# A change to a kernel

A Trainium2 kernel in raw Bass. Each change is traced through the code before it is run; then its result is given, and at the end why.

## The inputs

The reference program's inputs, by name, type and shape:

~~~text
x: float32 [16, 112, 256]
ctx_1024: float32 [16, 375, 256]
condB_tau: float32 [16]
fside_BxS2_0: float32 [16, 375]
L0_xcond_Wq: float32 [256, 256]
L0_xcond_bq: float32 [256]
L0_xcond_Wk: float32 [256, 256]
L0_xcond_bk: float32 [256]
L0_xcond_Wv: float32 [256, 256]
L0_xcond_bv: float32 [256]
L0_xcond_Wo: float32 [256, 256]
L0_xcond_bo: float32 [256]
L0_ffn_router_w: float32 [64, 256]
L0_ffn_e_bias: float32 [64]
L0_ffn_Wg: float32 [64, 256, 128]
L0_ffn_Wu: float32 [64, 256, 128]
L0_ffn_Wd: float32 [64, 128, 256]
L0_ffn_SWg: float32 [256, 256]
L0_ffn_SWu: float32 [256, 256]
L0_ffn_SWd: float32 [256, 256]
L1_xcond_Wq: float32 [256, 256]
L1_xcond_bq: float32 [256]
L1_xcond_Wk: float32 [256, 256]
L1_xcond_bk: float32 [256]
L1_xcond_Wv: float32 [256, 256]
L1_xcond_bv: float32 [256]
L1_xcond_Wo: float32 [256, 256]
L1_xcond_bo: float32 [256]
L1_ffn_Wg: float32 [8, 256]
L1_ffn_W1: float32 [8, 704, 256]
L1_ffn_W2: float32 [8, 256, 704]
L1_ffn_W3: float32 [8, 704, 256]
~~~

## The kernel

This version passes the check below. Parts that the changes do not touch are left out, as marked.

~~~python
from contextlib import ExitStack
import numpy as np
import concourse.bass as bass
import concourse.mybir as mybir
F32 = mybir.dt.float32
I32 = mybir.dt.int32
SP, PE, DVE, ACTE, POOL = mybir.EngineType.SP, mybir.EngineType.PE, mybir.EngineType.DVE, mybir.EngineType.Activation, mybir.EngineType.Pool
ALU = mybir.AluOpType
ACT = mybir.ActivationFunctionType
AX = mybir.AxisListType
P = 128
B, Q, S, D = 16, 112, 375, 256
# ... lines 13 to 24 left out
WIDE = D + 2
class Layer:
    def __init__(self, number, experts, chosen, inner, ring, unroll, all_used):
        self.number, self.E, self.K, self.I, self.ring, self.unroll, self.all_used = number, experts, chosen, inner, ring, unroll, all_used
        self.chunks = [min(P, inner - c) for c in range(0, inner, P)]
# ... lines 30 to 32 left out
        self.turns = (self.tiles - EDGE) // unroll
        self.up = KD * inner
        self.whole = inner // P
        self.cols = 2 * self.up + len(self.chunks) * D
L0 = Layer(0, 64, 8, 128, 8, 8, False)
L1 = Layer(1, 8, 2, 704, 2, 4, True)
LAYERS = (L0, L1)
TT = 256
SURE = TB * L0.K // P // L0.unroll * L0.unroll + EDGE
ROWS_AHEAD = 3
SURE_TURNS = (TB * L0.K // P - EDGE) // L0.unroll
# ... lines 44 to 63 left out
def build(nc, a, acc):
# ... lines 65 to 68 left out
    def sem(name):
        if name not in sems:
            sems[name] = ctx.enter_context(nc.semaphore(name))
        return sems[name]
    with ctx:
# ... lines 74 to 96 left out
        shared_buf = sb("shared_buf", [P, 4 * WIDE + 4 * D + 2 * 6 * P])
        pT = shared_buf[0:KT, 0:2 * QUAD * ST * Q].rearrange("p (u f) -> p u f", u=2 * QUAD)
        xb = [shared_buf[:, 0:4 * w].rearrange("p (u d) -> p u d", u=4) for w in (D, WIDE)]
        yb = shared_buf[:, 4 * WIDE:4 * WIDE + 4 * D].rearrange("p (u d) -> p u d", u=4)
        hT = shared_buf[:, 4 * WIDE + 4 * D:].rearrange("p (u f) -> p u f", u=2)
# ... lines 102 to 106 left out
        xns_buf = sb("xns", [Q, 4 * WIDE])
        xns = xns_buf[:, 0:4 * D].rearrange("p (u d) -> p u d", u=4)
        xns1 = xns_buf[:, :].rearrange("p (u k d) -> p u k d", u=2, k=L1.K)
        ids = sb("ids", [P, 4], I32)
# ... lines 111 to 114 left out
        yg = kept[0:Q, :].rearrange("p (u k d) -> p u k d", u=2, k=L0.K)
# ... lines 116 to 127 left out
        rw = [sb(f"rw{l}", [P, KD, L.E]) for l, L in enumerate(LAYERS)]
# ... lines 129 to 160 left out
        w8 = sb("w8", [Q, B, L0.K])
# ... lines 162 to 181 left out
        slotw = sb("slotw", [1, 2, L0.turns + 1, 8])
        packedf = sb("packedf", [1, 2, L0.turns + 1])
        packed = sb("packed", [1, 2, L0.turns + 1], I32)
# ... lines 185 to 187 left out
        zrow = sb("zrow", [P, WIDE])
# ... lines 189 to 191 left out
        ringbuf = sb("ringbuf", [P, max(L.ring * L.cols for L in LAYERS)])
        ring = [ringbuf[:, 0:L.ring * L.cols].rearrange("p (r c) -> p r c", r=L.ring) for L in LAYERS]
        xs_d = [nc.dram_tensor(f"xs_d{l}", [L.E * L.region + P, w], F32, kind="Internal").ap() for l, (L, w) in enumerate(zip(LAYERS, (D, WIDE)))]
# ... lines 195 to 206 left out
        def table_values(eng, row, first, count, top):
            return nc.values_load_multi_w_load_instructions(
                tabr[0:1, row, bass.ds(first, count)], engines=[eng], min_val=0, max_val=top,
                skip_runtime_bounds_check_because="the table holds rows and columns in range for any routing")[1]
        def counts(eng, row, first, count, top):
            handle = {SP: nc.sync, DVE: nc.vector}[eng]
            held = []
            for k, v in enumerate(table_values(eng, row, first, count, top)):
# ... lines 215 to 218 left out
        count_registers = {SP: [nc.sync.alloc_register(f"count{k}") for k in range(4)], DVE: [nc.vector.alloc_register(f"count{k}") for k in range(4)]}
# ... lines 220 to 242 left out
        s_xns = sem("xn2_copied")
        s_dv = sem("dve_chain")
        s_gat = [[sem(f"gathered{u}_part{p}") for p in range(4)] for u in range(2)]
        s_w8, s_acc, s_add = sem("weights_in_rows"), sem("residual_out"), sem("tile_added")
        s_cmb = sem("combined")
        s_route = sem("route_tables")
        s_tabm, s_tabi, s_tabj = sem("table_rows_mm"), sem("first_tables_in"), sem("other_tables_in")
        s_yrow, s_tiles = sem("output_rows_done"), sem("tiles_read_out")
        s_yi = sem("yidx_copied")
        s_zero, s_zero0 = sem("zeros_written"), sem("region_of_expert_0_zeroed")
        s_wl = [[sem(f"w{l}_in{s}") for s in range(L.ring)] for l, L in enumerate(LAYERS)]
        s_wr = [sem(f"experts{l}_ready") for l in range(2)]
        s_xfirst = [sem(f"first_xtile_in{u}") for u in range(4)]
        s_wfirst = [sem(f"first_w1_in{s}") for s in range(L1.ring)]
        s_xl = [[sem(f"xtile{l}_in{u}") for u in range(4)] for l in range(2)]
        s_yst = [sem(f"ytile_out{u}") for u in range(4)]
        s_txt, s_txe, s_gu, s_sil, s_h, s_dn, s_ye = ([sem(f"{x}{l}") for l in range(2)] for x in (
            "xtile_T", "xtile_T_ev", "gate_up_mm", "silu_done", "h_done", "down_mm", "y_ev"))
        s_pack = sem("slots_packed")
        s_stage = [sem(f"up_weights{l}_staged") for l in range(2)]
        s_sgu, s_ssil, s_sh, s_sdn, s_sev = (sem(x) for x in ("sh_up_mm", "sh_silu", "sh_h", "sh_down_mm", "sh_ev"))
        s_held = [sem(f"held_{e}") for e in ("sync", "vector", "gpsimd")]
        SH_CREDIT, SEV_CREDIT, SDN_CREDIT, YST_CREDIT = 2, 4, 1, 16
        WKV_IN, WQ_IN, REST_IN = 3 * 16, 16, (4 * 16, 3 * 16)
# ... lines 267 to 273 stand in the diff
                       ("ROW2", 0, 0), ("XT", 1, 4), ("BO", 0, 7), ("Q", 1, 5), ("MAX2", 0, 6)))
        FULL = ((("OT", -1, 4), ("V2", 1, 5), ("XT", 2, 6), ("V0", 1, 7)),
                (("O2T", -1, 4), ("Q", 2, 5), ("OP", -1, 6), ("V1", 1, 7)),
                (("K0", 2, 5), ("RK", -2, 4), ("XT2", -1, 6)),
                (("K1", 2, 4), ("LG", -1, 5)))
        OPENING_FULL = ((("K0", 2, 5),), (("Q", 2, 5),), (("K1", 2, 5),), ()), ((("K0", 2, 5),), (("K1", 2, 5),), (("XT", 2, 5),), (("Q", 2, 5),))
        SECOND_FULL = ((("OT", -1, 4), ("V2", 1, 5), ("V0", 1, 7)),
                       (("O2T", -1, 4), ("XT", 2, 5), ("OP", -1, 6), ("V1", 1, 7)),
                       (("K0", 2, 5), ("Q", 2, 4), ("XT2", -1, 6)),
                       (("K1", 2, 4), ("LG", -1, 5)))
        CLOSING_FULL = ((FULL[0],
                         (("O2T", -1, 1), ("OP", -1, 2), ("V1", 1, 3), ("RK", -2, 1)),
                         (("K0", 2, 1), ("XT2", -1, 3)),
                         (("K1", 2, 1), ("LG", -1, 2))),
                        (FULL[0],
                         (("O2T", -1, 1), ("OP", -1, 2), ("V1", 1, 3)),
# ... lines 290 to 293 left out
        def scattered_by(l, b, u):
            return (b - u) * (8 * LAYERS[l].K) + 16 * LAYERS[l].K + (16 * L0.K * B // 2 if l else 0)
# ... lines 296 to 329 left out
        def _(sp):
# ... lines 331 to 334 left out
            def key_rows(n, u, m):
                sp.wait_ge(ev[f"K{m}"], n + 1)
# ... lines 337 to 358 left out
            def stream(L):
# ... lines 360 to 392 left out
                sp.dma_start(xs_d[L.number][L.E * L.region:, :], zrow[:, 0:WIDE if L.number else D]).then_inc(s_zero, 16)
# ... lines 394 to 401 left out
            def load_tile(l, u, row):
                sp.dma_start(xb[l][:, u, :], xs_d[l][bass.ds(row, P), :]).then_inc(s_xfirst[u] if l else s_xl[0][u], 16)
            def tiles0():
# ... lines 405 to 420 left out
                with sp.Fori(0, L.turns) as i:
# ... lines 422 to 425 left out
            def tiles1():
                L = L1
                for first, count in ((0, B - 1), (B - 1, 1)):
                    sp.wait_ge(ev["OP"], B + first + count)
                    sp.dma_start(acc[first * Q:(first + count) * Q, :].rearrange("(b q) d -> q b d", q=Q), resid[:, first:first + count, :]).then_inc(s_acc, 16)
                for s in range(L.ring):
# ... lines 432 to 440 left out
                with sp.Fori(0, L.E // L.ring - 1) as i:
                    for s in range(L.ring):
                        done = counts(SP, 3, i * L.ring + (TT // 2 + s), 1, L.tiles + 1)[0]
                        sp.wait_ge(s_dn[1], done)
                        hold(sp)
                        sp.dma_start(ring[1][:, s, :], a["we1"][bass.ds(i * L.ring + (L.ring + s), 1)].rearrange("o p f -> (o p) f")).then_inc(s_wl[1][s], 16)
# ... lines 447 to 451 left out
            def scat_count(l, n):
                return 16 * (L0.K * (n if l == 0 else B // 2) + (L1.K * n if l else 0))
# ... lines 454 to 458 left out
        def _(pe):
# ... lines 460 to 470 left out
            def attention(L):
# ... lines 472 to 556 left out
                def idle(count, dst=bank[3]):
                    for _ in range(count):
                        pe.matmul(dst[:, 0:P], ident, ident, start=True, stop=True)
                def bias_rows():
                    project(bank[7][0:Q, 0:D], lambda k: bqkv[l][:, 2, k:k + 1].to_broadcast([P, Q]), lambda k: wo[l][:, k, :]).then_inc(s_bo, 1)
                def first():
# ... lines 563 to 567 left out
                    for j, r, k in FIRST_JOBS[l]:
# ... lines 569 to 577 left out
                        elif j == "FILL":
                            for sm, v in free[k]:
                                wait(pe, sm, v)
                            idle(r, bank[k])
# ... lines 582 to 594 left out
                def body(n, b, u):
# ... lines 596 to 603 left out
                    for i in range(NQ):
# ... lines 605 to 609 left out
                        for j, r, k in jobs_of(l, b)[i]:
# ... lines 611 to 619 left out
                            elif l and r == 2 and b == B - 1 and j in IDLE_FOR:
                                wait(pe, *prev)
                                idle(IDLE_FOR[j], bank[k])
# ... lines 623 to 625 left out
                def last():
                    n = base + B - 1
                    if l:
                        idle(2)
                    job("OT", n, 1, bank[4], [] if l else [(ev["K1"], n + 3)])
                    if l:
                        idle(3)
                    job("O2T", n, 1, bank[4], [(ev["OT"], n + 1)])
                    if l:
                        idle(2)
                    job("OP", n, 1, bank[6], [(ev["O2T"], n + 1)])
                    if l:
                        idle(2)
                    if l == 0:
                        pe.wait_ge(ev["LG"], n)
                        shared_up(0, 0, (0,))
                    job("RK", n - 1, 0, bank[4], [])
                    if l:
                        idle(8)
                    else:
                        shared_up(0, 0, (1,))
                    job("XT2", n, 1, bank[6], [(ev["OP"], n + 1)])
                    if l:
                        idle(2)
                    job("LG", n, 1, bank[5], [])
                    if l == 0:
                        shared_up(0, 1)
                        shared_up(1, 0, (0,))
                    else:
# ... lines 655 to 661 stand in the diff
                        shared_up(1, 1)
                        table_rows()
                        shared_down(1)
                def table_rows():
                    pe.wait_ge(s_route, TABLES_READY[l])
                    if l == 0:
                        pe.wait_ge(s_sh, SH_CREDIT + 3)
                    for r in range(5):
                        for j in range(2):
                            first_bank = bank[TABLE_BANK[l]], (r * 2 + j) * P, P
                            dst, col, width = first_bank if r < 2 else (bank[TABLE_BANK[l] + 1], j * P, P) if r == 2 else (bank[TABLE_BANK[l] + 1], 2 * P + (r - 3) * P + j * (P // 2), P // 2)
                            last = pe.matmul(dst[0:1, col:col + width], tabc[:, r, j:j + 1], ident[:, 0:width], start=True, stop=True)
                        if r in (1, 4):
                            last.then_inc(s_tabm, 1)
                at_first = first()
                bodies(pe, L, body, last)
                return table_rows
# ... lines 679 to 688 left out
            def shared_down(i, free={}):
                pe.wait_ge(s_sh, i * 2 + (2 + SH_CREDIT))
                for k, r in enumerate(quarters(i)):
# ... lines 692 to 702 left out
            def xt(l, t, u, dst):
# ... lines 704 to 707 left out
                for k in range(KD):
                    last = pe.transpose(dst[:, k * P:(k + 1) * P], xb[l][:, u, k * P:(k + 1) * P], ident)
                last.then_inc(s_txt[l], 1)
            def experts0():
# ... lines 712 to 730 left out
                slots = table_values(PE, 1, 0, EDGE, L.ring - 1)
# ... lines 732 to 742 left out
                def turn(i):
                    first = i * L.unroll + EDGE
                    slots8 = pe.snap(word, min_val=0, max_val=8 ** L.unroll - 1)
                    for u in range(L.unroll):
                        body(first + u, u % 4, pe.snap(((slots8 >> 3 * u) & 7) * L.cols))
                        if u == 3:
                            pe.reg_load(word, packed[0:1, 0, bass.ds(i + 1, 1)])
                def turns_from(i):
                    if i < L.turns:
                        with pe.If(end > i * L.unroll + EDGE):
                            turn(i)
                            turns_from(i + 1)
                with pe.Fori(0, SURE_TURNS) as i:
                    turn(i)
                turns_from(SURE_TURNS)
            def experts1(table_rows):
                L = L1
                def columns(first, count):
                    return list(table_values(PE, 1, first, count, (L.ring - 1) * L.cols))
                def gate_up(t, u):
                    pe.wait_ge(s_txe[1], t + 1)
                    pe.wait_ge(s_stage[1], t)
                    chunks(u, staged[:, u % 2], range(2 * L.whole + 1))
                def chunks(u, weights, some):
                    for c in some:
                        dst = chunk(u, c)
                        for k in range(KD):
                            last = pe.matmul(dst, weights[:, k * 2 * L.I + c * P:k * 2 * L.I + (c + 1) * P], xT[:, u % 2, k, :], start=(k == 0), stop=(k == KD - 1))
                        if c in (7, 2 * L.whole):
                            last.then_inc(s_gu[1], 1)
                def down(t, u, col):
                    pe.wait_ge(s_h[1], t * 2 + 2)
                    wait(pe, s_ye[1], t)
                    for c in range(len(L.chunks)):
                        last = pe.matmul(bank[7][:, 0:D], hT[:, u % 2, c * P:(c + 1) * P], ringbuf[:, bass.ds(col + 2 * L.up + c * D, D)],
                                         start=(c == 0), stop=(c == len(L.chunks) - 1))
                    last.then_inc(s_dn[1], 1)
                def body(t, u, behind):
                    gate_up(t, u)
# ... lines 782 to 793 stand in the diff
                xt(1, 1, 1, bank[6])
                for u in range(1, EDGE):
                    body(u, u, col[u - 1])
                end = tiles_end(PE)
                with pe.Fori(0, L.turns) as i:
                    first = i * L.unroll + EDGE
                    with pe.If(first - 1 < end):
                        col = columns(first - 1, L.unroll)
                        for u in range(L.unroll):
                            body(first + u, u % 4, col[u])
            for l in range(2):
                pe.sem_inc(s_dn[l], 1)
            pe.sem_inc(s_sdn, SDN_CREDIT)
            attention(L0)
            experts0()
            shared()
            table_rows = attention(L1)
            experts1(table_rows)
        @block.vector
        def _(dve):
# ... lines 814 to 826 left out
            def close():
                assert chain["n"] <= SPAN, chain["n"]
                after()
                dve.sem_inc(s_dv, SPAN - chain["n"])
                start(0)
            def start(base):
                chain["base"], chain["n"], chain["last"] = base * SPAN, 0, None
# ... lines 834 to 841 left out
            dve.memset(best2[:, L1.K:8], BIG).then_inc(s_ms, 1)
# ... lines 843 to 848 left out
            dve.tensor_scalar(zrow[:, D + 1:WIDE], con[:, C_T:C_T + 1], float(TB), None, ALU.add).then_inc(s_ms, 1)
# ... lines 850 to 858 left out
            def combine(b, u, part, parts=4):
                K = L0.K
                dve.wait_ge(s_gat[u][part], (b - u) * (8 * K // parts) + 16 * K // parts)
                for k in range(K * part // parts, K * (part + 1) // parts):
                    ins = after().scalar_tensor_tensor(at(resid, b), yg[:, u, k, :], at(w8, b)[:, k:k + 1], at(resid, b), ALU.mult, ALU.add)
                    if k < K - 1:
# ... lines 865 to 867 left out
            def attention(L):
                l, E, K = L.number, L.E, L.K
# ... lines 870 to 876 left out
                def job(j, n, b, u, src):
# ... lines 878 to 895 left out
                    elif j == "RK":
                        key, p8 = keys_of(b)
                        link(after().tensor_tensor(key[:, 0:E], src[0:Q, 0:E], run[0:Q, 0:E], ALU.add))
                        after().tensor_tensor(key[:, 0:E], key[:, 0:E], sel[:, 0:E], ALU.mult)
                        link_signal(dve.tensor_tensor(run[:, 0:E], run[:, 0:E], src[:, E:2 * E], ALU.add), ev[j], n + 1)
                    elif j == "SLOT":
                        key, p8 = keys_of(b)
                        if l == 0:
                            link(after().tensor_copy(at(keys, b), key[:, 0:E]))
                        after()
                        hold(dve)
                        link(dve.max(p8[:, :], key[:, 0:E]))
                        if in_layer(b, -2):
                            dve.wait_ge(s_scat[u], scattered_by(l, b - 2, u))
                            hold(dve)
# ... lines 911 to 926 stand in the diff
                        dve.wait_ge(s_lgx, n + 1)
                        link(after().tensor_scalar(sc[:, :], sg[:, :], 1.0, None, ALU.add))
                        link(after().reciprocal(sc[:, :], sc[:, :]))
                        link(after().tensor_tensor(sfc[:, :], sc[:, :], ebias[:, :], ALU.add))
                    elif l == 0 and part == 1:
                        after()
                        hold(dve)
                        for g in range(8):
                            ins = dve.max(g8[:, g, :], sfc[:, g * 8:(g + 1) * 8])
                        link(ins)
                        link(after().tensor_tensor(gs[:, :], g8[:, :, 0], g8[:, :, 1], ALU.add))
                    elif l == 0 and part == 2:
                        after()
                        hold(dve)
                        link(dve.max(g8[:, 0, :], gs[:, :]))
# ... lines 942 to 970 left out
                    elif part == 2:
# ... lines 972 to 974 left out
                        link(after().tensor_copy(best2[:, 0:K], g8[:, 0, 0:K]))
# ... lines 976 to 984 left out
                if l == 0:
                    WORK = ((("OT", -1), ("MAX", 0), ("R0", -2), ("R1", -2)),
                            (("MAX", 0), ("OP", -1), ("MOM2", -1), ("R2", -2), ("R3", -2)),
                            (("MAX", 0), ("RK", -2), ("MOM", 3), ("R4", -2)),
                            (("MAX", 0), ("SLOT", -2), ("W80", -2), ("W81", -2)))
                else:
                    WORK = ((("OT", -1), ("MAX", 0), ("C0", 3), ("C1", 3)),
                            (("MAX", 0), ("OP", -1), ("MOM2", -1), ("R1", -2), ("R2", -2), ("LN2", -1)),
                            (("MAX", 0), ("RK", -2), ("C2", 3), ("C3", 3), ("MOM", 3)),
                            (("MAX", 0), ("SLOT", -2), ("R3", -2), ("W80", -2), ("W81", -2), ("R0", -1)))
# ... lines 995 to 998 left out
                CLOSING_WORK = ((("OT", -1), ("MAX", 0), ("R0", -2), ("R1", -2)),
                                (("R2", -2), ("R3", -2), ("OP", -1), ("MOM2", -1)),
                                (("RK", -2), ("SLOT", -2), ("R4", -2)),
                                (("W80", -2), ("W81", -2), ("R0", -1)))
                def extra(j, n, b, u, k=None):
                    if j[0] == "R" and j[1].isdigit():
                        route(int(j[1]), n)
                    elif j[0] == "C":
                        combine(b, u, int(j[1]))
                    elif j == "MOM":
                        if l == 0 and isinstance(b, int) and b < 4:
                            dve.wait_ge(*((s_x, 16) if b < 3 else (s_xnext, 16)))
                        elif l == 0:
                            dve.wait_ge(s_xrow[u], (b - u - 2) * 8)
                        moments(0, n, at(resid, b))
                    else:
                        job(j, n, b, u, bank[k] if k else None)
# ... lines 1016 to 1028 left out
                def first():
                    opening(SP_ATTN[0])
                    for b in range(3):
                        extra("MOM", base + b, b, b % 2)
# ... lines 1033 to 1036 left out
                    close()
# ... lines 1038 to 1045 left out
                def first1():
                    opening(SP_OPEN)
                    shared_products(2, 0)
                    shared_products(2, 1)
                    for part in range(2):
                        extra(f"C{part}", base, 0, 0)
                    shared_products(3, 0)
                    for part in range(2, 4):
                        extra(f"C{part}", base, 0, 0)
                    extra("MOM", base, 0, 0)
# ... lines 1056 to 1059 left out
                    for part in range(2):
                        extra(f"C{part}", base + 1, 1, 1)
                    close()
                    start(SP_OPEN + 1)
                    shared_rows(3)
                    extra("C2", base + 1, 1, 1)
                    first_maxima(0)
                    extra("C3", base + 1, 1, 1)
                    extra("MOM", base + 1, 1, 1)
                    first_maxima(1)
                    normalise(base + 1, 1)
                    close()
                    start(SP_ATTN[1])
                    first_maxima(2)
                    bias()
                    close()
                def body(n, b, u):
                    start(b + (SP_ATTN[l] + 1))
                    for i in range(NQ):
# ... lines 1079 to 1082 left out
                        for j, r in (OPENING_WORK if l and b == 0 else CLOSING_WORK if l == 0 and b == B - 1 else WORK)[i]:
# ... lines 1084 to 1086 left out
                            elif in_layer(b, r):
                                extra(j, n + r, b + r, (u + r) % 2, home.get(j))
                    close()
                def last():
                    n, b = base + B - 1, B - 1
                    start(SP_ATTN[l] + 17)
                    route_of = ("R0", "R1", "R2", "R3") if l == 0 else ("R0", "R1", "R2")
                    weights = "R4" if l == 0 else "R3"
                    if l == 0:
                        order = [("OT", 0), ("R1", -1), ("R2", -1), ("R3", -1), ("OP", 0), ("MOM2", 0), ("RK", -1), ("SLOT", -1), ("LN2", 0), ("R4", -1), ("H00", 0)]
                        order += [(j, 0) for j in route_of] + [("RK", 0), ("SLOT", 0), ("H01", 0)]
                    else:
                        order = [("OT", 0)] + [(j, -1) for j in route_of[1:]] + [("OP", 0), ("MOM2", 0), ("RK", -1), ("LN2", 0)]
                        order += [("SLOT", -1), (weights, -1), ("W80", -1), ("W81", -1)] + [(j, 0) for j in route_of] + [(weights, 0), ("RK", 0), ("SLOT", 0), ("W80", 0), ("W81", 0)]
                    for j, r in order:
                        if j[0] == "H":
                            shared_products(int(j[1]), int(j[2]))
                        else:
                            extra(j, n + r, b + r if r <= 0 else 0, (r + 1) % 2, {"OT": 4, "OP": 6, "RK": 4}.get(j))
                    close()
                    tables(L)
                    if l == 0:
# ... lines 1109 to 1126 stand in the diff
            def tables(L):
                l, E, K, R = L.number, L.E, L.K, float(L.region)
                start(SP_TAB[l])
                c = C_R1 if l else C_R0
                link(after().tensor_tensor(cnt[:, 0:E], run[:, 0:E], con[:, c:c + E], ALU.subtract))
                def whole(t):
                    link(after().tensor_scalar(t, t, 12582912.0, None, ALU.add))
                    link(after().tensor_scalar(t, t, -12582912.0, None, ALU.add))
                link(after().tensor_scalar(ntile[:, 0:E], cnt[:, 0:E], 127.0 - 63.5, 1.0 / P, ALU.add, ALU.mult))
                whole(ntile[:, 0:E])
                if L.all_used:
                    link(after().tensor_scalar(ntile[:, 0:E], ntile[:, 0:E], 1.0, None, ALU.max))
                link(after().tensor_scalar(act[:, 0:E], ntile[:, 0:E], 0.5, None, ALU.is_gt))
                body = slice(ZEROS, ZEROS + E)
                link(after().scalar_tensor_tensor(cumA[:, body], act[:, 0:E], 1024.0, ntile[:, 0:E], ALU.mult, ALU.add))
# ... lines 1142 to 1148 left out
                whole(arank[:, 0:E])
# ... lines 1150 to 1181 left out
                dve.tensor_scalar(eti[:, :], eti[:, :], L.ring - 1, None, ALU.bitwise_and)
# ... lines 1183 to 1188 left out
                close()
# ... lines 1190 to 1193 left out
            def output_rows(b, pieces=(0, 1, 2, 3)):
                E = L0.E
                for piece in pieces:
                    if piece == 0:
                        link(after().scalar_tensor_tensor(kmax[:, 0:E], at(keys, b), 0.0, back[0:Q, 0:E], ALU.is_gt, ALU.mult))
                    elif piece == 1:
                        link(after().tensor_tensor(kmax[:, 0:E], kmax[:, 0:E], at(keys, b), ALU.add))
                    elif piece == 2:
                        after()
                        hold(dve)
                        link(dve.max(p8o[:, :], kmax[:, 0:E]))
                    else:
                        link_signal(after().tensor_scalar(at(yidx_all, b), p8o[:, :], -1.0, None, ALU.add), s_yrow, b + 1)
            def shared_products(i, m):
                dve.wait_ge(s_ssil, i * 2 + (m + 1))
                if m == 0:
                    wait(dve, s_sdn, (i - 1) * 4 + SDN_CREDIT)
                dve.tensor_tensor(hh[:, m, i % 2 * 4 * Q:(i % 2 + 1) * 4 * Q], sgate[:, m, 0:4 * Q], bank[2 * m + 1][:, 0:4 * Q], ALU.mult).then_inc(s_sh, 1)
            def shared_rows(i, part=(0, 1, 2, 3)):
                for k in part:
                    r = quarters(i)[k]
                    dve.wait_ge(s_sdn, i * 4 + (k + 1 + SDN_CREDIT))
                    link_signal(after().tensor_tensor(at(resid, i * 4 + r), bank[4 + r][0:Q, 0:D], at(resid, i * 4 + r), ALU.add), s_sev, i * 4 + (k + 1 + SEV_CREDIT))
            def weight_and_ids(u):
                dve.tensor_copy(gate_w[:, u:u + 1], xb[1][:, u, D:D + 1])
                dve.tensor_copy(ids[:, u:u + 1], xb[1][:, u, D + 1:WIDE])
            def xT_ev(l, t, u, src):
                dve.wait_ge(s_txt[l], t + 1)
                if l:
                    wait(dve, s_add, t * 16 - 48)
                    hold(dve)
                    weight_and_ids(u)
                dve.tensor_copy(xT[:, u % 2, :, :].rearrange("p k t -> p (k t)"), src[:, 0:D]).then_inc(s_txe[l], 1)
            def experts0(weights_of_last):
                L = L0
                def stage(t, u, col):
                    if isinstance(t, int) and t < EDGE:
                        dve.wait_ge(s_wr[0], t + 1)
                    dve.wait_ge(s_txt[0], t + 1)
                    wait(dve, s_gu[0], t - 1)
                    dve.tensor_copy(staged0[:, u % 2, :], ringbuf[:, bass.ds(col, 2 * L.up)]).then_inc(s_stage[0], 1)
                def h(t, u):
                    dve.wait_ge(s_sil[0], t + 1)
                    dve.tensor_tensor(hT[:, u % 2, 0:P], sgate[:, u % 2, 0:P], bank[u % 2][:, P:2 * P], ALU.mult).then_inc(s_h[0], 1)
# ... lines 1238 to 1243 left out
                start(SP_LATE)
                for j in range(2):
                    slots = tabr[0:1, 1, EDGE + 2 * j:EDGE + 2 * j + (L.turns + 1) * L.unroll].rearrange("o (i u) -> o i u", u=L.unroll)
                    ins = after().tensor_tensor(slotw[:, j], slots, con[0:1, C_W:C_W + 8].unsqueeze(1).to_broadcast([1, L.turns + 1, L.unroll]), ALU.mult)
# ... lines 1248 to 1250 left out
                close()
                start(SP_PACK)
                shared_rows(0)
                end = tiles_end(DVE)
                slots = table_values(DVE, 1, 0, EDGE + 2, L.ring - 1)
                for u in range(2):
                    xT_ev(0, u, u, bank[2 + u])
                    stage(u, u, slots[u] * L.cols)
                shared_rows(1)
                h(0, 0)
                for u in range(4):
                    body(u, u, slots[u + 2] * L.cols)
                    if u < ROWS_AHEAD:
                        output_rows(u)
                after()
# ... lines 1266 to 1272 stand in the diff
                        body(first + u, u % 4, dve.snap(((slots8 >> 3 * u) & 7) * L.cols))
                        if u == 3:
# ... lines 1275 to 1292 stand in the diff
                            turn(i)
                            turns_from(i + 1)
                turns_from(at_turn)
                dve.memset(rinv[:, :], 0.0).then_inc(s_tiles, 1)
            def experts1():
                L = L1
                four, rest = slice(0, 4 * P), slice(4 * P, 5 * P)
                mixed = slice(5 * P, 6 * P)
                def h(t, u):
                    s = u % 2
                    dve.wait_ge(s_sil[1], t * 2 + 1)
                    dve.tensor_tensor(hT[:, s, four], sgate[:, s, four], bank[s * 3 + 1][:, :], ALU.mult).then_inc(s_h[1], 1)
                    dve.wait_ge(s_sil[1], t * 2 + 2)
                    dve.tensor_tensor(hT[:, s, rest], sgate[:, s, rest], chunk(u, 9), ALU.mult)
                    dve.tensor_tensor(hT[64:P, s, mixed], sgate[64:P, s, mixed], chunk(u, 10)[64:P], ALU.mult).then_inc(s_h[1], 1)
# ... lines 1308 to 1311 left out
                def columns(first, count):
                    cols = table_values(DVE, 1, first, count, (L.ring - 1) * L.cols)
                    return list(zip(cols, counts(DVE, 2, first, count, L.E)))
# ... lines 1315 to 1322 left out
                with dve.Fori(0, L.turns) as i:
# ... lines 1324 to 1328 left out
            weights_of_last = attention(L0)
            experts0(weights_of_last)
# ... lines 1331 to 1333 left out
        def _(act):
            def attention(L):
# ... lines 1336 to 1402 left out
                def zero_rows(b, u):
# ... lines 1404 to 1407 left out
                    elif u % (B // L.E) == 0:
                        act.dma_start(xs_d[l][bass.ds(b * rows, P), :], zrow[:, 0:WIDE]).then_inc(s_zero, 16)
                    if l == 0 and b == B - 4:
                        act.dma_start(xs_d[1][P:L1.region, :].rearrange("(t p) d -> p t d", p=P),
                                      zrow[:, 0:WIDE].unsqueeze(1).to_broadcast([P, L1.region // P - 1, WIDE])).then_inc(s_zero0, 16)
# ... lines 1413 to 1459 left out
                def last():
# ... lines 1461 to 1470 left out
                    if l == 0:
# ... lines 1472 to 1474 left out
                        table_in()
                def table_in():
                    act.wait_ge(s_tabm, 2 * l + 1)
                    act.activation(tabr[0:1, 0:2, :].rearrange("o k t -> o (k t)"), bank[TABLE_BANK[l]][0:1, :], ACT.Copy).then_inc(s_tabi, 1)
                first()
                bodies(act, L, body, last)
                return table_in
# ... lines 1482 to 1485 left out
            def experts0():
# ... lines 1487 to 1507 left out
                def turn(i):
                    for u in range(L.unroll):
                        body(i * L.unroll + (EDGE + u), u % 4)
                def turns_from(i):
                    if i < L.turns:
                        with act.If(end > i * L.unroll + EDGE):
                            turn(i)
                            turns_from(i + 1)
                with act.Fori(0, SURE_TURNS) as i:
                    turn(i)
                turns_from(SURE_TURNS)
            def experts1(table_in):
                L = L1
                def silu(t, u):
                    s = u % 2
                    act.wait_ge(s_gu[1], t * 2 + 1)
                    act.activation(sgate[:, s, 0:4 * P], bank[s * 3][:, :], ACT.Silu).then_inc(s_sil[1], 1)
                    act.wait_ge(s_gu[1], t * 2 + 2)
                    act.activation(sgate[:, s, 4 * P:5 * P], chunk(u, 8), ACT.Silu)
                    act.activation(sgate[64:P, s, 5 * P:6 * P], chunk(u, 10)[0:64], ACT.Silu).then_inc(s_sil[1], 1)
                def y_ev(t, u):
                    act.wait_ge(s_dn[1], t + 2)
                    wait(act, s_add, t * 16 - 48)
                    act.activation(yb[:, u, :], bank[7][:, 0:D], ACT.Identity, scale=gate_w[:, u:u + 1]).then_inc(s_ye[1], 1)
                def body(t, u, behind):
# ... lines 1533 to 1541 stand in the diff
                act.wait_ge(s_tabi, 2)
                act.wait_ge(s_tabj, 2)
                end = tiles_end(ACTE)
                with act.Fori(0, L.turns) as i:
                    first = i * L.unroll + EDGE
                    with act.If(first - 1 < end):
                        for u in range(L.unroll):
                            body(first + u, u % 4, True)
            for u in range(EDGE):
                act.sem_inc(s_yst[u], YST_CREDIT)
            act.wait_ge(s_con, 32)
            act.wait_ge(s_ms, 8)
            attention(L0)
            experts0()
            for i, m in ((2, 0), (2, 1), (3, 0), (3, 1)):
                shared_silu(i, m)
            table_in = attention(L1)
            experts1(table_in)
        @block.gpsimd
        def _(pool):
# ... lines 1562 to 1591 left out
            def copy_rows(L, n, b):
# ... lines 1593 to 1599 left out
                else:
                    for k in range(L.K):
                        pool.tensor_copy(xns1[:, s, k, 0:D], xn2[:, s, :])
                    pool.tensor_scalar(xns1[:, s, :, D + 1], con[0:Q, C_T:C_T + 1].to_broadcast([Q, L.K]), float(b * Q), None, ALU.add).then_inc(s_xns, 1)
            def scatter(L, n, b, first, count):
# ... lines 1605 to 1609 left out
                for k in range(first, first + count):
# ... lines 1611 to 1616 left out
            def gather(b, u, first=0, count=L0.K):
# ... lines 1618 to 1620 left out
                for k in range(first, first + count):
                    pool.indirect_dma_start(yg[:, u, k, :], None, y_d, bass.IndirectOffsetOnAxis(ap=yidx[:, u, k:k + 1], axis=0)).then_inc(s_gat[u][k * 4 // L0.K], 16)
            def attention(L):
# ... lines 1624 to 1700 left out
                def body(n, b):
                    (body1 if l else body0)(n, b)
                    if L.all_used and b == B - 2:
                        for s in range(L.ring):
                            pool.dma_start(ring[l][:, s, :], a[f"we{l}"][s]).then_inc(s_wfirst[s], 16)
                def last():
# ... lines 1707 to 1709 left out
                    scatter(L, n - 1, b - 1, 0, L.K)
# ... lines 1711 to 1713 left out
                    scatter(L, n, b, 0, L.K)
# ... lines 1715 to 1718 left out
            def experts0():
                L = L0
                def load(e, s):
                    pool.dma_start(ring[0][:, s, :], a["we0"][bass.ds(e, 1)].rearrange("o p f -> (o p) f")).then_inc(s_wl[0][s], 16)
                def expert_of(r):
                    return pool.value_load(tabr[0:1, 3, bass.ds(r, 1)], min_val=0, max_val=L.E - 1)
                def loaded(s, count):
                    pool.wait_ge(s_wl[0][s], count)
# ... lines 1727 to 1729 left out
                for s in range(L.ring):
                    load(expert_of(s), s)
                for s in range(L.ring):
                    loaded(s, 16)
                count = pool.value_load(tabr[0:1, 4, 0:1], min_val=1, max_val=L.E)
                with pool.Fori(0, L.E // L.ring - 1) as i:
                    for s in range(L.ring):
                        r = i * L.ring + (L.ring + s)
                        with pool.If(r < count):
                            done = pool.value_load(tabr[0:1, 3, bass.ds(i * L.ring + (TT // 2 + s), 1)], min_val=1, max_val=L.tiles + 1)
                            pool.wait_ge(s_dn[0], done)
                            load(expert_of(r), s)
                        if s:
                            with pool.If(r - 1 < count):
                                loaded(s - 1, i * 16 + 32)
                    with pool.If(i * L.ring + (2 * L.ring - 1) < count):
                        loaded(L.ring - 1, i * 16 + 32)
# ... lines 1747 to 1751 left out
                    pool.wait_ge(done, landed)
                    hold(pool)
            def experts1():
                L = L1
                def load_tile(t, u, row):
                    pool.wait_ge(s_txe[1], t - 3)
                    pool.dma_start(xb[1][:, u, :], xs_d[1][bass.ds(row, P), :]).then_inc(s_xl[1][u], 16)
                def add_tile(t, u):
                    pool.wait_ge(s_ye[1], t + 1)
                    wait(pool, s_add, t * 16)
                    hold(pool)
                    pool.indirect_dma_start(acc, bass.IndirectOffsetOnAxis(ap=ids[:, u:u + 1], axis=0), yb[:, u, :], None, compute_op=ALU.add).then_inc(s_add, 16)
                def rows_of(first):
                    return table_values(POOL, 0, first, EDGE, L.E * L.region)
                pool.wait_ge(s_tabi, 2)
                pool.wait_ge(s_tabj, 2)
                rows = rows_of(EDGE)
                pool.wait_ge(s_acc, 3 * 16)
                for u in range(EDGE):
                    load_tile(EDGE + u, u, rows[u])
                    if u:
                        add_tile(u - 1, u - 1)
                end = tiles_end(POOL)
                with pool.Fori(0, L.turns) as i:
                    first = i * L.unroll + EDGE
                    with pool.If(first - 1 < end):
                        rows = rows_of(first + EDGE)
                        for u in range(L.unroll):
                            load_tile(first + (EDGE + u), u, rows[u])
                            add_tile(first + (u - 1), (u - 1) % 4)
            attention(L0)
            experts0()
            attention(L1)
            experts1()
def chunks_first(w):
    return np.ascontiguousarray(w.reshape(KD, P, -1).transpose(1, 0, 2))
def layout(i):
# ... lines 1789 to 1809 left out
    cut = [slice(c, c + w) for c, w in zip(range(0, L1.I, P), L1.chunks)]
# ... lines 1811 to 1813 left out
    whole = L1.whole * P
    down = np.concatenate([w2[:, :whole], np.zeros((L1.E, len(L1.chunks) * P - L1.I, D), np.float32), w2[:, whole:]], 1)
# ... lines 1816 to 1828 left out
~~~

## The check

Each version is built for the chip and then run in the instruction-level simulator with its race detector on. The run must end, and the outputs must be finite and agree with the reference within bounds. A version can fail by a data race, a semaphore race, a deadlock, NaN or inf, wrong values, a read of memory that it has not written, or a refusal by the build. The simulator fills memory that was never written with NaN and refuses most reads of bytes that still belong to an earlier tile.

## Change 1, to the kernel above

~~~diff
--- before.py
+++ after.py
@@ -267,7 +267,7 @@
         TABLES_READY = 1, 2
         def quarters(i):
             return 0, 1, 2, 3
-        SP_ATTN, SP_TAB, SP_LATE, SP_PACK, SP_ROWS, SP_LAST, SP_OPEN = (0, 39), (18, 57), 19, 20, 21, (25, 30, 36), 37
+        SP_ATTN, SP_TAB, SP_LATE, SP_PACK, SP_ROWS, SP_OPEN = (0, 36), (18, 54), 19, 20, 21, 34
         FIRST_JOBS = ((("K0", 0, 6), ("V2", 0, 7), ("K1", 0, 6), ("XT", 0, 7), ("Q", 0, 6), ("XT", 1, 7), ("V0", 0, 6), ("V1", 0, 7), ("K0", 1, 6), ("K1", 1, 7), ("ROW0", 0, 0),
                        ("Q", 1, 6), ("BO", 0, 7), ("ROW1", 0, 0), ("MAX0", 0, 6), ("V2", 1, 5), ("V0", 1, 7), ("MAX1", 0, 6), ("ROW2", 0, 0), ("V1", 1, 4), ("XT", 2, 5), ("MAX2", 0, 6)),
                       (("XT", 0, 0), ("Q", 0, 1), ("DOWN3", 0, 4), ("V2", 1, 4), ("ROW0", 0, 0), ("V0", 1, 5), ("MAX0", 0, 6), ("ROW1", 0, 0), ("V1", 1, 7), ("MAX1", 0, 6),
@@ -655,7 +655,7 @@
                         idle(13)
                     job("RK", n, 1, bank[4], [(ev["RK"], n)])
                     if l:
-                        idle(32)
+                        idle(48)
                     if l == 0:
                         shared_up(1, 0, (1,))
                         shared_down(0, {0: (ev["RK"], n + 1)})
@@ -782,12 +782,11 @@
                     xt(1, t + 1, (u + 1) % 4, bank[6])
                     if behind is not None:
                         down(t - 1, (u - 1) % 4, behind)
+                table_rows()
                 xt(1, 0, 0, bank[6])
                 pe.wait_ge(s_txe[1], 1)
                 pe.wait_ge(s_wfirst[0], 16)
-                chunks(0, ring[1][:, 0], range(4))
-                table_rows()
-                chunks(0, ring[1][:, 0], range(4, 2 * L.whole + 1))
+                chunks(0, ring[1][:, 0], range(2 * L.whole + 1))
                 pe.wait_ge(s_tabi, 2)
                 pe.wait_ge(s_tabj, 2)
                 col = columns(0, EDGE - 1)
@@ -911,16 +910,18 @@
                         link_signal(after().tensor_scalar(idx[:, u, :], p8[:, :], -1.0, None, ALU.add), s_idx, n + 1)
                     elif j[:2] == "W8":
                         key, p8 = keys_of(b)
-                        half = int(j[2]) * K // 2
+                        parts = 2 if j[3:] == "" else 4
+                        first_k = int(j[2]) * K // parts
+                        last_part = int(j[2]) == parts - 1
                         after()
-                        for k in range(half, half + K // 2):
+                        for k in range(first_k, first_k + K // parts):
                             into = xns1[:, u, k, D:D + 1] if l else w8row[:, k:k + 1]
                             ins = dve.scalar_tensor_tensor(eq[:, k, 0:E], key[:, 0:E], p8[:, k:k + 1], coef[:, 0:E], ALU.is_equal, ALU.mult, accum_out=into)
-                        if l and half:
+                        if l and last_part:
                             link_signal(ins, s_w8, b + 1)
                         else:
                             link(ins)
-                        if l == 0 and half:
+                        if l == 0 and last_part:
                             link(after().tensor_copy(at(w8, b), w8row[:, 0:K]))
                 def route(part, n):
                     if l == 0 and part == 0:
@@ -1109,18 +1110,17 @@
                         shared_products(1, 1)
                         table_in()
                     else:
+                        table_in()
                         dve.wait_ge(s_txt[1], 1)
                         weight_and_ids(0)
-                        table_in()
                 def table_in():
                     dve.wait_ge(s_tabm, 2 * l + 2)
                     other = bank[TABLE_BANK[l] + 1]
                     dve.tensor_copy(tabr[0:1, 2, :], other[0:1, 0:2 * P])
                     halves = other[0:1, 2 * P:4 * P].rearrange("o (k j p) -> o k j p", k=2, j=2)
                     dve.tensor_copy(tabr[0:1, 3:5, :].rearrange("o k (j p) -> o k j p", j=2)[:, :, :, 0:P // 2], halves).then_inc(s_tabj, 1)
-                def weights_of_last(k):
-                    for j, b in ((("W80", B - 2), ("W81", B - 2)), (("R4", B - 1), ("W80", B - 1)), (("W81", B - 1),))[k]:
-                        extra(j, b, b, b % 2)
+                def weights_of_last(j, b):
+                    extra(j, b, b, b % 2)
                 (first1 if l else first)()
                 bodies(dve, L, body, last)
                 return weights_of_last
@@ -1266,7 +1266,7 @@
                 word = dve.alloc_register("slots_ahead")
                 dve.reg_load(word, packed[0:1, 1, 0:1])
                 close()
-                def turn(i, beside=None):
+                def turn(i, beside=None, between=None):
                     first = i * L.unroll + EDGE
                     slots8 = dve.snap(word, min_val=0, max_val=8 ** L.unroll - 1)
                     for u in range(L.unroll):
@@ -1275,18 +1275,20 @@
                             dve.reg_load(word, packed[0:1, 1, bass.ds(i + 1, 1)])
                         if beside and u % 2:
                             beside(u // 2)
-                def rows_turns(first, count, k):
-                    with dve.Fori(0, count) as i:
-                        start(i + (SP_ROWS + first + k))
-                        turn(i + first, lambda piece: output_rows(i + (first + ROWS_AHEAD), (piece,)))
-                        close()
-                at_turn = 0
-                for k, turns in enumerate((4, 4, 5)):
-                    rows_turns(at_turn, turns, k)
-                    at_turn += turns
-                    start(SP_LAST[k])
-                    weights_of_last(k)
+                        elif between and u // 2 < len(between):
+                            weights_of_last(*between[u // 2])
+                def rows_turn(i, between=None):
+                    start(i + SP_ROWS)
+                    turn(i, lambda piece: output_rows(i + ROWS_AHEAD, (piece,)), between)
                     close()
+                with dve.Fori(0, 4) as i:
+                    rows_turn(i)
+                rows_turn(4, [(f"W8{q}q", B - 2) for q in range(4)])
+                rows_turn(5, [("R4", B - 1)] + [(f"W8{q}q", B - 1) for q in range(3)])
+                rows_turn(6, [("W83q", B - 1)])
+                with dve.Fori(0, 6) as i:
+                    rows_turn(i + 7)
+                at_turn = 13
                 def turns_from(i):
                     if i < L.turns:
                         with dve.If(end > i * L.unroll + EDGE):
@@ -1533,9 +1535,9 @@
                     silu(t, u)
                     if behind:
                         y_ev(t - 1, (u - 1) % 4)
+                table_in()
                 act.wait_ge(s_txt[1], 1)
                 act.activation(xT[:, 0, :, :].rearrange("p k t -> p (k t)"), bank[6][:, 0:D], ACT.Copy).then_inc(s_txe[1], 1)
-                table_in()
                 silu(0, 0)
                 for u in range(1, 4):
                     body(u, u, True)
~~~

### Trace

1. The hunks, in order.
 - SP_* constants: SP_LAST goes, SP_OPEN becomes 34, SP_ATTN[1] 36, SP_TAB[1] 54. These are bases for `s_dv`.
 - PE `last`: for l = 1, `idle(32)` becomes `idle(48)`, writing bank 3.
 - PE `experts1`: `table_rows()` now precedes `xt(1, 0, 0, bank[6])`, and the `chunks` of tile 0 are issued in one call.
 - DVE job "W8": a "q" suffix selects quarters. It touches `eq`, `w8row`, `w8` and `s_w8`.
 - DVE `last` for l = 1: `table_in()` now precedes the `s_txt[1]` wait and `weight_and_ids(0)`.
 - `weights_of_last` now takes (j, b).
 - DVE turns: `between` is added, and `rows_turn` runs 4 + 3 + 6 turns.
 - ACT `experts1`: `table_in()` now comes before the copy of bank 6 into `xT`.

2. Span numbering. `close` raises `s_dv` to (base+1)*SPAN, so bases must be contiguous in execution order. Layer 0: 0, then bodies `b + 1`, then `last` at 17, TAB 18, LATE 19, PACK 20. `rows_turn(i)` starts i + 21: the first loop gives 21 to 24, single turns 25, 26 and 27, and the second loop (7 to 12) 28 to 33. SP_OPEN is 34, `start(SP_OPEN + 1)` is 35, and SP_ATTN[1] is 36. Layer 1 bodies begin at 37, `last` is 36 + 17 = 53, and TAB is 54. No number is skipped or repeated. The old layout had three more spans (25, 30, 36), and all three shifted constants fell by exactly 3.

3. Turn and row coverage. TB is 16 * 112 = 1792, so 1792 * 8 / 128 = 112 tiles are certain. With the opening four bodies, (112 - 4) // 8 = 13 turns are certain. The new code runs 4 + 1 + 1 + 1 + 6 = 13 and sets `at_turn = 13`. `output_rows(i + ROWS_AHEAD)` covers b = 3 to 15 after the opening 0 to 2. `s_yrow` therefore still reaches b + 1 in order, up to 16. `packed[... ds(i + 1, 1)]` receives 5, 6 and 7 in the single turns, then 8 to 13 in the loop, so the reload sequence is unbroken.

4. Does `elif between and u // 2 < len(between)` fire at the right places? It pairs with `if beside and u % 2`, so it runs at u = 0, 2, 4, 6, giving indices 0, 1, 2, 3. Turn 4 issues W80q, W81q, W82q, W83q for B - 2. Turn 5 issues R4 for B - 1, then W80q, W81q, W82q. Turn 6 issues W83q only, because 1 < 1 fails at u = 2. In `turns_from`, both optional arguments are None. Every part runs once.

5. Quarter arithmetic. L0.K = 8, parts = 4: `first_k` = 0, 2, 4, 6, two instructions each, covering columns 0 to 7 of `w8row`. `last_part` holds only for digit 3, where the copy into `at(w8, b)` follows. For unsuffixed names parts = 2: layer 0 gives 0 and 4, and layer 1 with K = 2 gives 0 and 1. `s_w8` is signalled only for digit 1, as `if l and half` did. `j[:2] == "W8"` catches "W83q", and `extra` sends it to `job` because its first letter is neither R nor C.

6. Could the copy read an unfinished `w8row`? The Trainium skill says that DVE's automatic per-op DRAIN does not make a same-engine read after write safe; a semaphore does. Each quarter ends with `link(ins)`, and the copy is `link(after().tensor_copy(...))`, so it waits for the last quarter's final instruction on a strict FIFO engine. The next row's W80q begins with `after()` too, behind that copy. R4 rewrites `coef` only in turn 5, after all of B - 2's readers.

7. What is live across the interleaving? `kmax` is written by piece 0 at u = 1 and read at u = 3 and u = 5, with a W8 quarter at u = 2 and u = 4. A quarter writes `eq[:, k, 0:E]` and `w8row`. Would `eq` overlap `kmax`? Their allocations are left out; the printed names differ, and `p8o` stands apart from the `p8` of `keys_of`. Nothing printed shows an overlap. State lasting the other way (`coef`, `w8row[0:4]`, `key`) already crossed whole `output_rows` turns in the old split between k = 1 and k = 2.

8. Chain length against `assert chain["n"] <= SPAN`. Turn 4 has four quarter links, one copy and three row links: 8. Turn 5 has R4's links, three quarters and three row links. R4's body and SPAN are left out, but attention bodies place many more jobs in one span, R4 among them.

9. PE move: which banks do the tables use? TABLE_BANK is left out. In the passing code `chunks(0, ..., range(4))` finished before the tables and was read afterwards by `silu` from bank 0, so neither table bank is 0. The chunks from 4 upward followed with no table-read wait, which bars their banks. Bank 6 held the tile transpose, still being read by ACT. Now bank 6 and all those chunk banks are written after the tables and are disjoint from them, so no table value is overwritten before it is read. `body(1, ...)` and `down` into bank 7 still follow `pe.wait_ge(s_tabi, 2)` and `s_tabj`.

10. Are earlier readers of the table banks finished? `table_rows` waits `s_route >= 2`, raised by DVE in `tables`, which follows every RK and SLOT, and through `s_lgx` the routing of the last LG. The lost delay of `xt` carried no needed fence for banks 4 or 5. The idles writing bank 3 are on PE itself, before the tables, in program order.

11. Is overwriting `tabr` earlier safe against layer 0's readers? ACT and DVE now write it after `s_tabm` 3 and 4 without waiting for `s_txt[1]`. Those counts need layer 1's whole attention. DVE's SLOT there waits `s_scat`, so Pool is past `experts0`; PE itself issues the increments. SP feeds layer 1's rows after `tiles0`, though its exact order is left out. The tables cannot precede those reads.

12. Deadlock? PE's `table_rows` needs only `s_route`, signalled before DVE enters `table_in`. DVE then waits `s_tabm` 4 and ACT 3, both raised before PE's `xt`. Afterwards PE raises `s_txt[1]`; ACT copies bank 6 and raises `s_txe[1]`; DVE runs `weight_and_ids(0)`. PE waits `s_txe[1] >= 1` only after its `xt`. No cycle forms, and Pool and SP receive `s_tabi` and `s_tabj` sooner.

13. Does `gate_w` column 0 still precede its reader? `y_ev(0)` waits `s_dn[1] >= 2`; `down(0)` waits `s_h[1] >= 2`; DVE raises that in `h(0)`, after `weight_and_ids(0)` in queue order. Pool reads `ids` after `s_ye`. Both are covered.

14. Weighing. No fault follows from the printed lines. The riskiest new access is the W8 quarter between pieces of `output_rows`; `link(ins)` with the following `after()` closes its ordering, with hidden scratch aliasing the residual doubt. The moved table path rests on `pe.wait_ge(s_route, TABLES_READY[l])`. The forecast is that the version passes.

Verdict before the run: it passes the check (chance of passing: 87 in 100).

### Result

The version failed with a data race.

~~~text
RaceCondition: Single-core race (core 0)
WRITE(shared_buf) without proper synchronization with prior op READ(shared_buf) which is DVE instruction #2221, but this WRITE is only synchronized with DVE instructions through #2220. The current op is SDMA packets on SWDGE queue 0 (qPoolDynamic) engines 0,1,2,3,4,5,6,7,8,9,10,11,12,13,14,15 (#322 on engine 0).
Prior Instruction I-17331 : DVE TensorCopy wait:S[xtile_T1]>=1 out=[dt.float32@gate_w_set:[[4, 128], [1, 1]]] in=[dt.float32@shared_buf_set+256:[[3592, 128], [1, 1]]] 
Current Instruction I-23676 :  PL DMACopy out=[dt.float32@shared_buf_set:[[3592, 128], [1, 258]], R64[Pool_bcreg0_lo:Pool_bcreg0_hi]] in=[dt.float32@xs_d1_set:R[Pool_tmp_23674][[258, 128], [1, 258]], R64[Pool_bcreg0_lo:Pool_bcreg0_hi]] queue=qPoolDynamic mode=Copy oob_is_err=True cce_op=AluOpType.bypass single_packet=False ant_dge_precooked=False  update:S[xtile1_in0]+=16
~~~

## Trying a fix

The message sets Pool's load of `xb[1][:, 0, :]` (offset 0, 258 columns, `xtile1_in0`) against DVE #2221, which reads column 256 into `gate_w`: the first copy of `weight_and_ids(0)`. Pool is synchronized only through DVE #2220. `load_tile(4, 0, rows[0])` waits `s_txe[1]` for 1, which ACT raises after copying bank 6, and, earlier, `s_tabj` for 2. Before the change DVE raised that 2 behind `weight_and_ids(0)`; moving `table_in()` ahead of it left both copies unfenced. Step 13 checked their consumers, not this overwriting of their source. Later tiles are covered, since `xT_ev` raises `s_txe[1]` after its copies. Pool needs a DVE signal behind the `ids` copy. A third count on `s_tabj` supplies it and keeps the tables first.

~~~diff
--- before.py
+++ after.py
@@ -1113,5 +1113,5 @@
                         table_in()
                         dve.wait_ge(s_txt[1], 1)
-                        weight_and_ids(0)
+                        weight_and_ids(0).then_inc(s_tabj, 1)
                 def table_in():
                     dve.wait_ge(s_tabm, 2 * l + 2)
@@ -1217,5 +1217,5 @@
             def weight_and_ids(u):
                 dve.tensor_copy(gate_w[:, u:u + 1], xb[1][:, u, D:D + 1])
-                dve.tensor_copy(ids[:, u:u + 1], xb[1][:, u, D + 1:WIDE])
+                return dve.tensor_copy(ids[:, u:u + 1], xb[1][:, u, D + 1:WIDE])
             def xT_ev(l, t, u, src):
                 dve.wait_ge(s_txt[l], t + 1)
@@ -1767,5 +1767,5 @@
                     return table_values(POOL, 0, first, EDGE, L.E * L.region)
                 pool.wait_ge(s_tabi, 2)
-                pool.wait_ge(s_tabj, 2)
+                pool.wait_ge(s_tabj, 3)
                 rows = rows_of(EDGE)
                 pool.wait_ge(s_acc, 3 * 16)
~~~

The third increment sits on the second copy, so Pool's wait covers both reads before tile 4 overwrites slot 0. Waits for 2 elsewhere stay valid: the third count follows the second in DVE's order, as `s_tabm` already does. No cycle is added, because the count needs only `s_txt[1]`, on which Pool's `s_txe[1]` wait already rests. What remains is a fault later in layer 1 that this message hid; the moved table reads had already run. Chance of passing: 88 in 100.

The patched version passed the check.

The run confirms that Pool's first load no longer overtakes the two DVE reads; the patched version was not run on a chip. The patch cures the fault and keeps the change whole. Pool's wait also holds `rows_of(EDGE)`, which does not need the third count; a wait for 3 could stand just before the loads. The forecast's "needs only `s_txt[1]`" omits `table_in`'s `s_tabm` wait, which Pool's former wait already covered.

## Why change 1 failed

The rule, from the message and the code: an overwrite must be ordered after every read of the old bytes, on whichever engine. Before the change, `weight_and_ids(0)` stood ahead of `table_in()` on the in-order DVE queue, so `s_tabj` reaching 2 protected both reads.

On a chip the harm is possible: the Trainium skill's architecture page says engines run in parallel and are ordered only by semaphores. A late DVE would take tile 4's weights and row ids for tile 0. How often that happens was not run.

The trace in hindsight. Step 13 missed it. It asked whether "`gate_w` column 0 still precede[s] its reader" and checked only the destinations `gate_w` and `ids`. It never asked who next overwrites the source, `xb[1][:, 0, :]`. Step 12 noted that "Pool and SP receive `s_tabi` and `s_tabj` sooner" but looked only for a cycle, not for what the later `s_tabj` had guaranteed.

The printed code showed it: `pool.wait_ge(s_txe[1], t - 3)` asks for 1 at t = 4, and that increment sits on ACT's copy of bank 6.

Step 14 therefore named the wrong riskiest access and rested the moved table path on `s_route`, which orders table inputs, not reads of `shared_buf`. Step 9 also gave a false reason for bank 6: before the change PE passed `pe.wait_ge(s_txe[1], 1)` ahead of `table_rows()`, so ACT's copy of bank 6 had finished and was not "still being read by ACT". That argument does not show that bank 6 is no table bank, though the patched version passed with the moved order. Step 10's fence through `s_lgx` rests on left-out lines: the only printed wait on it stands under `if l == 0 and part == 0`, and the tables in question are layer 1's.

The numbering of spans in step 2, the 13 turns in step 3 and the quarter arithmetic in step 5 recount correctly.

To carry over. When an instruction that signals a semaphore is moved ahead of other accesses on the same engine, list every waiter on that semaphore. Check whether a waiter, or work ordered behind it, overwrites bytes that those accesses read, or touches bytes that they write, with no other wait that covers them. A first iteration whose usual completion signal comes from another engine needs its own check.
